# A change to a kernel

A Trainium2 kernel in raw Bass. Each change is traced through the code before it is run; then its result is given, and at the end why.

## The inputs

The reference program's inputs, by name, type and shape:

~~~text
x: float32 [16, 256, 256]
ctx_1024: float32 [16, 256, 256]
L0_xattn_Wq1: float32 [16, 256, 16]
L0_xattn_bq1: float32 [16, 16]
L0_xattn_Wk1: float32 [16, 256, 16]
L0_xattn_bk1: float32 [16, 16]
L0_xattn_Wv1: float32 [16, 256, 16]
L0_xattn_bv1: float32 [16, 16]
L0_xattn_Wo1: float32 [256, 256]
L0_xattn_bo1: float32 [256]
L0_xattn_Wq2: float32 [16, 256, 16]
L0_xattn_bq2: float32 [16, 16]
L0_xattn_Wk2: float32 [16, 256, 16]
L0_xattn_bk2: float32 [16, 16]
L0_xattn_Wv2: float32 [16, 256, 16]
L0_xattn_bv2: float32 [16, 16]
L0_xattn_Wo2: float32 [256, 256]
L0_xattn_bo2: float32 [256]
L0_ffn_W_gate: float32 [256, 8]
L0_ffn_b_gate: float32 [8]
L0_ffn_W1: float32 [8, 256, 256]
L0_ffn_b1: float32 [8, 256]
L0_ffn_W2: float32 [8, 256, 256]
L0_ffn_b2: float32 [8, 256]
~~~

## The kernel

This version passes the check below. Parts that the changes do not touch are left out, as marked.

~~~python
from contextlib import ExitStack
import concourse.bass as bass
from concourse import mybir
F32 = mybir.dt.float32
F32R = mybir.dt.float32r
BF16 = mybir.dt.bfloat16
U32 = mybir.dt.uint32
ALU = mybir.AluOpType
ACT = mybir.ActivationFunctionType
AX = mybir.AxisListType
P = 128
B = 16
S = 256
D = 256
H = 16
HD = D // H
E = 8
EPS = 1e-5
C2 = D // P
HALF = H // 2
HI, LO = 0, 1
# ... lines 22 to 25 left out
DMA_INC = 16
FILL_DMAS = 2 * len(BLOCKS)
SMALL = 8
WQ1, WK1, WV1, WQO, WK2, WV2, WO2 = range(7)
BQ1, BK1, BQ2, BK2, BO1, B1 = 0, 2, 4, 6, 8, 10
NBCOL = B1 + 2 * E
# ... lines 32 to 46 stand in the diff
def per(name):
    return PER_SEQUENCE.get(name, 1)
def at(p, k):
    return p[0] + k, p[1] + k
def exists(p):
    return 0 <= p[1] < B
def unit_before(layer, p):
    near, far = (("B", at(p, -2)), ("A", at(p, -1))) if layer == "A" else (("A", at(p, 1)), ("B", at(p, -1)))
    return near if exists(near[1]) else far if exists(far[1]) else None
def job_before(n, j):
    for back in range(1, 4 * len(JOBS)):
        turn, place = divmod(n - 2 * back, len(JOBS))
        _, _, name, off, number = JOBS[place]
        p = at(j, turn + off)
        if exists(p):
            return name, p, number
        if j[1] + turn < -1:
            return None
    return None
# ... lines 66 to 80 stand in the diff
    with ctx:
        def sb(name, shape, dt):
            return ctx.enter_context(nc.sbuf_tensor(name, shape, dt))
        def sem(name):
            return ctx.enter_context(nc.semaphore(name))
        w_att = sb("w_att", [P, 7, 2, C2, D], F32R)
        w_up = sb("w_up", [P, E, 2, C2, D], F32R)
        w_down = sb("w_down", [P, E, 2, C2, D], F32R)
        wg_raw = sb("wg_raw", [P, C2, E], F32)
        wg_sb = sb("wg_sb", [P, 2, C2, E], F32R)
        bias = sb("bias", [P, NBCOL], F32)
        rows = sb("rows", [P, 3, D], F32)
        bg_sb = sb("bg_sb", [P, E], F32)
        b2_sb = sb("b2_sb", [E, D], F32)
        cst = sb("cst", [P, NCONST], F32)
        stack = {c: sb(f"stack{c}", [P, HALF, 2, S], F32R) for c in "AB"}
        staging = sb("staging", [P, 4, C2, S], F32R)
        val = {c: sb(f"val{c}", [P, 2, H, 2 * HD], F32) for c in "AB"}
        act_t = sb("act_t", [P, 2, C2, S], F32R)
        h_t = sb("h_t", [P, 2, C2, S], F32R)
        o_t = sb("o_t", [P, 2, C2, S], F32R)
        ctx_raw = sb("ctx_raw", [P, C2, S], F32)
        prob = sb("prob", [P, HALF, 2 * S], F32)
        hid = sb("hid", [P, 2, 2, C2, S], F32R)
# ... lines 105 to 110 stand in the diff
        mx = {c: sb(f"mx{c}", [P, 2, H], F32) for c in "AB"}
        mrow = sb("mrow", [HALF, S], F32R)
        rden = sb("rden", [P, H], F32)
        stats = sb("stats", [P, 2, 6], F32)
        mv = sb("mv", [P, 2, 2], F32)
        rstd = sb("rstd", [P, 2], F32)
        gate = sb("gate", [P, 2, E], F32)
        top = sb("top", [P, 2, E], F32)
        top_at = sb("top_at", [P, 2, E], U32)
        top_f = sb("top_f", [P, 2, E], F32)
        first = sb("first", [P, 2, E], F32)
        second = sb("second", [P, 2, E], F32)
        wexp = sb("wexp", [P, 2, E], F32)
        wexp_t = sb("wexp_t", [E, S], F32)
# ... lines 125 to 134 left out
        raw_lo = sem("raw_lo")
# ... lines 136 to 142 left out
        ctx_loaded = sem("ctx_loaded")
        out_stored = sem("out_stored")
        ln1 = sem("ln1")
        ln2 = sem("ln2")
        ctx_split = sem("ctx_split")
        res_ready = sem("res_ready")
        acc_ready = sem("acc_ready")
        y_added = sem("y_added")
        gate_step = sem("gate_step")
        relu_done = sem("relu_done")
        hid_hi = sem("hid_hi")
        hid_lo = sem("hid_lo")
# ... lines 155 to 160 left out
        masked = sem("masked")
        av_done = {c: sem(f"av_done{c}") for c in "AB"}
        heads_out = {c: sem(f"heads_out{c}") for c in "AB"}
        inverted = {c: sem(f"inverted{c}") for c in "AB"}
# ... lines 165 to 170 stand in the diff
        def alone(engine):
            engine.sem_inc(passed, 1)
        block = ctx.enter_context(nc.Block())
        RAW = [("att", WQ1), ("att", WK1), ("att", WV1), ("att", WK2), ("att", WV2), ("att", WO2)]
        ATT = len(RAW)
        RAW += [(m, e) for e in range(E) for m in ("up", "down")]
        def raw_slot(n):
            return heads[:, 2 * (n % 4):2 * (n % 4) + 2, :]
# ... lines 179 to 181 left out
        def _(sp):
            sp.dma_start(bias[:], bcol).then_inc(small_in, DMA_INC)
            sp.dma_start(cst[:], const).then_inc(small_in, DMA_INC)
            sp.dma_start(rows[:], brow.partition_broadcast(P)).then_inc(small_in, DMA_INC)
            sp.dma_start(bg_sb[:], bg.partition_broadcast(P)).then_inc(small_in, DMA_INC)
            sp.dma_start(b2_sb[:], b2).then_inc(small_in, DMA_INC)
            sp.dma_start(wg_raw[:], wg.rearrange("(c p) e -> p c e", p=P)).then_inc(small_in, DMA_INC)
            sp.dma_start(x_in[:], x[0].rearrange("(t p) d -> p t d", p=P)).then_inc(x_loaded, DMA_INC)
            sp.dma_start(relu[:, 0], watt[7].rearrange("(c p) n -> p c n", p=P)).then_inc(small_in, DMA_INC)
            sp.dma_start(acc[:], watt[WQO].rearrange("(c p) n -> p c n", p=P)).then_inc(small_in, DMA_INC)
            def load_raw(n):
                kind, i = RAW[n]
                src = {"att": watt, "up": w1, "down": w2}[kind][i]
                if n >= 4:
                    sp.wait_ge(raw_lo, n - 3)
                sp.dma_start(raw_slot(n), src.rearrange("(c p) n -> p c n", p=P)).then_inc(raw_in[n % 4], DMA_INC)
            for n in range(ATT + 4):
# ... lines 199 to 208 stand in the diff
                if exists(at(p, -1)):
                    sp.wait_ge(st_done[layer], H * p[0] - HALF * (1 - half))
                for c in range(2):
                    for r, (q, k) in enumerate(BLOCKS):
                        low = (P // 2) * c + HD * r
                        sp.dma_start(
                            stack[layer][low:low + HD, 4 * half:4 * half + 4, :, :].bitcast(F32),
                            staging[(P // 2) * c:(P // 2) * (c + 1), q:k + 1:k - q, half, :].bitcast(F32),
                        ).then_inc(filled[layer, half], DMA_INC)
            def maxima(layer, p, half):
                sp.wait_ge(read["mt" + layer], 2 * p[0] + half + 1)
# ... lines 220 to 226 stand in the diff
                    maxima("A", a, 1)
                if exists(at(j, 2)):
                    sp.wait_ge(done["xt"], j[0] + 2)
                    alone(sp)
                    sp.dma_start(x_in[:], x[j[0] + 2].rearrange("(t p) d -> p t d", p=P)).then_inc(x_loaded, DMA_INC)
                if exists(nxt):
# ... lines 233 to 261 stand in the diff
            for c in "AB":
                nc.gpsimd.memset(val[c][:], 1.0).then_inc(ones_set, 1)
                nc.gpsimd.memset(stack[c][:, :, :, :].bitcast(F32), -1.0).then_inc(ones_set, 1)
            pool.wait_ge(small_in, SMALL * DMA_INC)
            nc.gpsimd.tensor_copy(wg_sb[:, HI], wg_raw[:]).then_inc(wg_split, 1)
            pool.wait_ge(wg_split, 1)
            nc.gpsimd.tensor_tensor(wg_sb[:, LO], wg_raw[:], wg_sb[:, HI], ALU.subtract).then_inc(wg_split, 1)
            def split_context(p):
                pool.wait_ge(ctx_loaded, DMA_INC * (p[0] + 1))
                v1 = at(p, 1) if exists(at(p, 1)) else p
                pool.wait_ge(done["v1"], v1[0] + 1)
                if exists(at(p, -1)):
                    pool.wait_ge(done["v2"], p[0])
                alone(pool)
                nc.gpsimd.tensor_copy(act_t[:, HI], ctx_raw[:]).then_inc(ctx_split, 1)
                pool.wait_ge(ctx_split, 2 * p[0] + 1)
                nc.gpsimd.tensor_tensor(act_t[:, LO], ctx_raw[:], act_t[:, HI], ALU.subtract).then_inc(ctx_split, 1)
            def root(counter, p):
# ... lines 280 to 291 stand in the diff
                            diagonal = prob[:, step % HALF, P:3 * P].rearrange("p (b q) -> p b q", b=2)
                            alone(pool)
                            nc.gpsimd.affine_select(out=diagonal, in_=diagonal, compare_op=ALU.is_ge, fill=0.0, base=0,
# ... lines 295 to 301 stand in the diff
                            pool.wait_ge(res_loaded, DMA_INC * (old[0] + 1))
                            for t in range(2):
                                nc.gpsimd.tensor_tensor(x_res[:, t], x_res[:, t], rows[:, 2], ALU.add).then_inc(res_ready, 1)
                        if (slot, step) == (1, 3) and exists(a):
                            split_context(a)
            iterations(nc.gpsimd, body)
        def mrow_free(engine, name, p, number):
            c = name[-1]
            if number == 1:
                engine.wait_ge(mrow_in[c, 0], DMA_INC * (p[0] + 1))
            else:
                before = unit_before(c, p)
                if before:
                    engine.wait_ge(mrow_in[before[0], 1], DMA_INC * (before[1][0] + 1))
        def o_t_free(engine, layer, p):
            if layer == "A":
                if exists(at(p, -2)):
                    engine.wait_ge(done["wo"], p[0] - 1)
                elif exists(at(p, -1)):
                    engine.wait_ge(done["q2"], p[0])
            elif exists(at(p, 1)):
                engine.wait_ge(done["q2"], p[0] + 2)
            else:
                engine.wait_ge(done["wo"], p[0])
        def staging_free(engine, name, p):
            before = unit_before("A" if name[-1] == "1" else "B", p)
            if before:
                for half in range(2):
                    engine.wait_ge(filled[before[0], half], FILL_DMAS * DMA_INC * (before[1][0] + 1))
        @block.scalar
        def _(act):
            act.wait_ge(small_in, SMALL * DMA_INC)
            def raw_high(n):
                kind, i = RAW[n]
                act.wait_ge(raw_in[n % 4], DMA_INC * (n // 4 + 1))
                nc.scalar.activation(split_to(kind, i, HI), raw_slot(n), ACT.Copy).then_inc(raw_hi, 1)
# ... lines 338 to 353 left out
            def heads_copy(layer, p, half):
# ... lines 355 to 358 left out
                nc.scalar.activation(heads[:, 2 * half:2 * half + 2, :],
                                     o_bank[half][:, :].rearrange("p (g q) -> p g q", g=2), ACT.Copy) \
                    .then_inc(heads_out[layer], 1)
            def evacuate(n, name, p, number):
                g = g_bank[n % 2][:, :].rearrange("p (c s) -> p c s", c=2)
                if name not in high and name not in ("w1", "mtA", "mtB"):
                    return
                act.wait_ge(done[name], count(name, p, number))
                if name in ("xt", "ht"):
                    if name == "xt" and exists(at(p, -2)):
                        act.wait_ge(done["v2"], p[0] - 1)
                    elif name == "xt" and exists(at(p, -1)):
                        act.wait_ge(done["v1"], p[0])
                    if name == "ht" and exists(at(p, -1)):
                        act.wait_ge(done["w1"], E * p[0])
                    nc.scalar.activation((act_t if name == "xt" else h_t)[:, HI], g, ACT.Copy).then_inc(high[name], 1)
                elif name in ("mtA", "mtB"):
                    mrow_free(act, name, p, number)
                    nc.scalar.activation(mrow[:], g_bank[n % 2][0:HALF, 0:S], ACT.Copy).then_inc(read[name], 1)
                elif name in ("otA", "otB"):
# ... lines 379 to 395 stand in the diff
                    for c in range(C2):
# ... lines 397 to 403 stand in the diff
                        if exists(p):
# ... lines 405 to 410 stand in the diff
                            heads_copy("A", a, 0)
                        if (slot, step) == (1, 1) and exists(a):
# ... lines 413 to 422 stand in the diff
            def raw_low(n):
                kind, i = RAW[n]
                dve.wait_ge(raw_hi, n + 1)
                nc.vector.tensor_tensor(split_to(kind, i, LO), raw_slot(n), split_to(kind, i, HI), ALU.subtract) \
                    .then_inc(raw_lo, 1)
            for n in range(ATT):
                raw_low(n)
            dve.wait_ge(folded_hi, 1)
            nc.vector.tensor_tensor(w_att[:, WQO, LO, :, :], g_bank[0][:, :].rearrange("p (c n) -> p c n", c=C2),
# ... lines 432 to 449 stand in the diff
            def row_max(layer, p, h):
                dve.wait_ge(s_done[layer], H * p[0] + h + 1)
                if h % HALF == 0 and exists(at(p, -1)):
                    dve.wait_ge(done["mt" + layer], 2 * p[0] + h // HALF - 1)
                col = HALF * (h // HALF) + 4 * (h % 2) + h % HALF // 2
                s = s_bank[h % 2]
                if layer == "B":
                    nc.vector.tensor_reduce(mx["B"][:, :, col:col + 1], s[:, :].rearrange("p (c k) -> p c k", c=2),
                                            AX.X, ALU.max).then_inc(max_done["B"], 1)
                    return
                alone(dve)
                nc.vector.tensor_tensor_reduce(out=s[:, 0:P], in0=s[:, 0:P], in1=cst[:, CAUSAL + P:CAUSAL + 2 * P],
                                               scale=1.0, scalar=-3e38, op0=ALU.add, op1=ALU.max,
                                               accum_out=mx["A"][:, 0, col:col + 1])
                nc.vector.tensor_tensor_reduce(out=s[:, S:2 * S], in0=s[:, S:2 * S], in1=cst[:, CAUSAL:CAUSAL + 2 * P],
                                               scale=1.0, scalar=-3e38, op0=ALU.add, op1=ALU.max,
# ... lines 466 to 475 stand in the diff
                elif name in ("hdA", "hdB"):
                    layer = name[-1]
                    pairs = g_bank[n % 2][:, :].rearrange("p (h e) -> p h e", h=H)
                    nc.vector.reciprocal(rden[:, :].rearrange("p (h e) -> p h e", e=1), pairs[:, :, HD:HD + 1]) \
# ... lines 480 to 483 left out
                    dve.wait_ge(inverted[layer], count(name, p, number))
                    nc.vector.tensor_tensor(o_tok[:, number, :].rearrange("p (h e) -> p h e", h=H), pairs[:, :, 0:HD],
                                            rden[:, :].rearrange("p (h e) -> p h e", e=1).to_broadcast([P, H, HD]),
                                            ALU.mult).then_inc(read[name], 1)
                elif name in ("otA", "otB"):
                    dve.wait_ge(high[name], count(name, p, number))
                    nc.vector.tensor_tensor(o_t[:, LO, number, :], g[:, 0, :], o_t[:, HI, number, :], ALU.subtract) \
                        .then_inc(read[name], 1)
                elif name in ("v1", "v2"):
                    layer = "A" if name == "v1" else "B"
                    if exists(at(p, -1)):
                        dve.wait_ge(av_done[layer], 4 * p[0])
                    for t in range(2):
                        ins = nc.vector.tensor_tensor(val[layer][:, t, :, 0:HD],
                                                      g[:, t, :].rearrange("p (h e) -> p h e", h=H),
                                                      rows[:, 0 if layer == "A" else 1, :].rearrange("p (h e) -> p h e", h=H),
                                                      ALU.add)
# ... lines 501 to 511 stand in the diff
                    if exists(at(p, -1)):
                        dve.wait_ge(done["bw"], p[0])
                    nc.vector.tensor_copy(wexp_t[:], g_bank[n % 2][0:E, 0:S]).then_inc(read["wt"], 1)
                elif name == "bw":
                    order = y_order.index(("bw", 0))
                    dve.wait_ge(y_added, (E + 1) * p[0] + order)
                    nc.vector.tensor_tensor(acc[:], g, acc[:], ALU.add).then_inc(y_added, 1)
                elif name == "w2":
# ... lines 520 to 528 stand in the diff
                    col, hi, lo = {"q1": (BQ1, QHI, QLO), "k1": (BK1, KHI, KLO),
                                   "q2": (BQ2, QHI, QLO), "k2": (BK2, KHI, KLO)}[name]
                    dve.wait_ge(high[name], 2 * (p[0] + 1))
                    for c in range(C2):
                        ins = nc.vector.scalar_tensor_tensor(out=staging[:, lo, c, :], in0=g[:, c, :],
                                                             scalar=bias[:, col + c:col + c + 1], in1=staging[:, hi, c, :],
                                                             op0=ALU.add, op1=ALU.subtract)
                    ins.then_inc(read[name], 1)
            def gating(n, p):
                g = g_bank[n % 2][:, 0:2 * E].rearrange("p (t e) -> p t e", t=2)
                base = 9 * p[0]
                for t in range(2):
                    nc.vector.tensor_tensor(gate[:, t, :], g[:, t, :], bg_sb[:], ALU.add).then_inc(gate_step, 1)
                dve.wait_ge(gate_step, base + 2)
                alone(dve)
                for t in range(2):
                    nc.vector.max(top[:, t, :], gate[:, t, :]).then_inc(gate_step, 1)
                dve.wait_ge(gate_step, base + 4)
# ... lines 547 to 552 stand in the diff
                for t in range(2):
                    for k, place in enumerate((first, second)):
                        ins = nc.vector.tensor_scalar(place[:, t, :], cst[:, EXPERTS:EXPERTS + E], top_f[:, t, k:k + 1],
                                                      top[:, t, k:k + 1], ALU.is_equal, ALU.mult)
                ins.then_inc(gate_step, 1)
# ... lines 558 to 581 stand in the diff
            for o in range(C2):
                for c in range(C2):
                    last = nc.tensor.matmul(g_bank[0][:, o * D:(o + 1) * D], relu[:, 0, c, o * P:(o + 1) * P], acc[:, c, :],
                                            start=(c == 0), stop=(c == C2 - 1))
            last.then_inc(fold_done, 1)
            for o in range(C2):
                for c in range(C2):
                    last = nc.tensor.matmul(g_bank[1][:, o:o + 1], acc[:, c, o * P:(o + 1) * P],
                                            bias[:, BO1 + c:BO1 + c + 1], start=(c == 0), stop=(c == C2 - 1))
            last.then_inc(fold_done, 1)
            pe.wait_ge(folded, 2)
            pe.wait_ge(raw_lo, ATT)
            pe.wait_ge(wg_split, 2)
            pe.wait_ge(ones_set, 4)
            def product(g, weights, data, weights_stay, width=D):
                still, moving = (weights, data) if weights_stay else (data, weights)
                for o in range(2):
                    for c in range(C2):
                        for a, b in ((HI, HI), (HI, LO), (LO, HI)):
                            last = nc.tensor.matmul(g[:, o * width:(o + 1) * width], still[:, a, c, o * P:(o + 1) * P],
                                                    moving[:, b, c, :], start=(c == 0 and a == b),
                                                    stop=(c == C2 - 1 and a == LO))
                return last
            def transpose_chunks(g, data):
                for t in range(2):
                    for c in range(C2):
                        last = nc.tensor.transpose(g[:, c * S + t * P:c * S + (t + 1) * P],
                                                   data[:, t, c * P:(c + 1) * P], cst[:, IDENT:IDENT + P])
                return last
            def job(n, name, p, number, j):
                g = g_bank[n % 2]
                before = job_before(n, j)
# ... lines 614 to 620 stand in the diff
                        pe.wait_ge(gate_step, 9 * p0[0] + 2)
                    else:
                        pe.wait_ge(read[name0], count(name0, p0, number0))
                if name == "xt":
                    pe.wait_ge(ln1, 8 * (p[0] + 1))
                    last = transpose_chunks(g, x_in)
                elif name == "ht":
                    pe.wait_ge(ln2, 8 * (p[0] + 1))
                    last = transpose_chunks(g, x_res)
                elif name in ("q1", "k1"):
                    pe.wait_ge(read["xt"], p[0] + 1)
                    last = product(g, w_att[:, WQ1 if name == "q1" else WK1], act_t, True)
                elif name == "v1":
                    pe.wait_ge(read["xt"], p[0] + 1)
                    last = product(g, w_att[:, WV1], act_t, False)
                elif name == "k2":
                    pe.wait_ge(ctx_split, 2 * (p[0] + 1))
                    last = product(g, w_att[:, WK2], act_t, True)
                elif name == "v2":
                    pe.wait_ge(ctx_split, 2 * (p[0] + 1))
                    last = product(g, w_att[:, WV2], act_t, False)
                elif name == "q2":
                    pe.wait_ge(read["otA"], 2 * (p[0] + 1))
                    last = product(g, w_att[:, WQO], o_t, True)
                elif name == "wo":
                    pe.wait_ge(read["otB"], 2 * (p[0] + 1))
                    last = product(g, w_att[:, WO2], o_t, False)
                elif name == "gate":
                    pe.wait_ge(read["ht"], p[0] + 1)
                    last = product(g, wg_sb, h_t, False, width=E)
                elif name == "w1":
                    pe.wait_ge(read["ht"], p[0] + 1)
                    if p[1] == 0:
                        pe.wait_ge(raw_lo, ATT + 2 * number + 1)
                    last = product(g, w_up[:, number], h_t, True)
                elif name == "w2":
                    pe.wait_ge(hid_lo, count("w2", p, number))
                    if p[1] == 0:
                        pe.wait_ge(raw_lo, ATT + 2 * number + 2)
                    last = product(g, w_down[:, number], hid[:, number % 2], False)
                elif name in ("hdA", "hdB"):
                    pe.wait_ge(heads_out[name[-1]], count(name, p, number))
                    for t in range(2):
                        for k in range(2):
                            last = nc.tensor.transpose(g[:, (2 * t + k) * P:(2 * t + k + 1) * P],
                                                       heads[:, 2 * number + k, t * P:(t + 1) * P],
                                                       cst[:, IDENT:IDENT + P])
                elif name in ("otA", "otB"):
                    pe.wait_ge(read["hd" + name[-1]], count(name, p, number))
# ... lines 670 to 672 left out
                elif name == "wt":
                    pe.wait_ge(gate_step, 9 * (p[0] + 1))
                    for t in range(2):
                        last = nc.tensor.transpose(g[0:E, t * P:(t + 1) * P], wexp[:, t, :], cst[:, IDENT:IDENT + P])
                elif name == "bw":
                    pe.wait_ge(read["wt"], p[0] + 1)
# ... lines 679 to 681 left out
                else:
                    layer = name[-1]
                    pe.wait_ge(max_done[layer], H * p[0] + HALF * (number + 1))
                    for t in range(2):
                        last = nc.tensor.transpose(g[0:HALF, t * P:(t + 1) * P],
# ... lines 687 to 694 stand in the diff
                if h >= 2:
                    pe.wait_ge(max_done[layer], H * p[0] + h - 1)
                else:
                    before = unit_before(layer, p)
# ... lines 699 to 706 left out
            def shifted(layer, p, h):
                if h % HALF == 0:
                    pe.wait_ge(mrow_in[layer, h // HALF], DMA_INC * (p[0] + 1))
# ... lines 710 to 722 left out
            def values(layer, p, group):
                ready = masked if layer == "A" else exp_done["B"]
                pe.wait_ge(ready, H * p[0] + 4 * group + 4)
                if group == 0:
                    pe.wait_ge(read["v1" if layer == "A" else "v2"], p[0] + 1)
# ... lines 728 to 732 left out
                base = S * (group % 2)
                for c in range(2):
                    for i in range(4):
                        h = 4 * group + i
                        if layer == "A":
                            src = prob[:, h % HALF, S:2 * S] if c == 0 else prob[:, h % HALF, P:S]
                            lo = base + P * c
                        else:
                            src = prob[:, h % HALF, S * c:S * (c + 1)]
                            lo = base
                        last = nc.tensor.matmul(o[32 * i:32 * i + 32, lo:base + S], val[layer][:, c, h, :], src,
# ... lines 744 to 750 stand in the diff
                    last_unit = ("B", old) if slot == 0 else ("A", a)
                    for step in range(H):
                        if exists(s_unit[1]):
                            scores(*s_unit, step)
                        if exists(t_unit[1]):
                            shifted(*t_unit, step)
                        for n, name, p, number in steps_of(slot, step, j):
                            job(n, name, p, number, j)
                        if step == 1 and exists(last_unit[1]):
                            values(*last_unit, 3)
                        if step in (5, 9, 13) and exists(t_unit[1]):
                            values(*t_unit, (step - 5) // 4)
            iterations(nc.tensor, body)
# ... lines 764 to 785 left out
    before = np.arange(P)[:, None] >= np.arange(P)[None, :]
# ... lines 787 to 800 left out
~~~

## The check

Each version is built for the chip and then run in the instruction-level simulator with its race detector on. The run must end, and the outputs must be finite and agree with the reference within bounds. A version can fail by a data race, a semaphore race, a deadlock, NaN or inf, wrong values, a read of memory that it has not written, or a refusal by the build. The simulator fills memory that was never written with NaN and refuses most reads of bytes that still belong to an earlier tile. The race detector takes semaphore waits and drains, with what follows from them, as order. Queue order serves between TensorE's matmuls and transposes, except in the row-tile case below; on another engine it does not order a compute instruction's write after an earlier compute instruction's read, whatever the distance. It also counts as data races, when nothing orders them, two engines on one PSUM bank and 32-partition quadrant, reads included; two matmuls from different row tiles of one tiling mode into one bank and quadrant; and two Pool instructions in which different Q7 cores both read or both write the same 16 partitions, the cores being counted from each operand's start partition. A wait on an engine's compute instruction covers its earlier compute instructions. Most reads of SBUF or PSUM bytes last written under another tensor's name are refused, padding included.

## Change 1, to the kernel above

~~~diff
--- before.py
+++ after.py
@@ -32,15 +32,14 @@
 IDENT, CAUSAL, EXPERTS, POWER = 0, P, 3 * P, 3 * P + E
 NCONST = POWER + 2
 JOBS = [
-    (0, 0, "v2", -1, 0), (0, 1, "mtA", 0, 1), (0, 2, "xt", 1, 0), (0, 3, "hdB", -2, 1), (0, 4, "q1", 1, 0),
-    (0, 5, "otB", -2, 1), (0, 5, "k1", 1, 0), (0, 6, "wo", -2, 0), (0, 9, "mtB", -1, 0), (0, 9, "ht", -2, 0),
-    (0, 10, "hdA", 0, 0), (0, 10, "gate", -2, 0), (0, 11, "w1", -2, 0), (0, 12, "otA", 0, 0), (0, 12, "w1", -2, 1),
-    (0, 13, "w2", -2, 0), (0, 14, "w1", -2, 2), (0, 15, "w2", -2, 1),
-    (1, 0, "w1", -2, 3), (1, 1, "mtB", -1, 1), (1, 1, "w2", -2, 2), (1, 2, "v1", 1, 0), (1, 3, "hdA", 0, 1),
-    (1, 3, "w1", -2, 4), (1, 4, "w2", -2, 3), (1, 5, "otA", 0, 1), (1, 5, "w1", -2, 5), (1, 6, "q2", 0, 0),
-    (1, 7, "w2", -2, 4), (1, 8, "k2", 0, 0), (1, 9, "mtA", 1, 0), (1, 9, "w1", -2, 6), (1, 10, "hdB", -1, 0),
-    (1, 10, "w2", -2, 5), (1, 11, "w1", -2, 7), (1, 12, "otB", -1, 0), (1, 12, "w2", -2, 6), (1, 13, "wt", -2, 0),
-    (1, 14, "bw", -2, 0), (1, 15, "w2", -2, 7),
+    (0, 0, "w2", -3, 5), (0, 1, "mtA", 0, 1), (0, 2, "v2", -1, 0), (0, 3, "hdB", -2, 1), (0, 3, "w1", -3, 7),
+    (0, 4, "xt", 1, 0), (0, 4, "w2", -3, 6), (0, 5, "otB", -2, 1), (0, 6, "q1", 1, 0), (0, 7, "wo", -2, 0),
+    (0, 8, "k1", 1, 0), (0, 10, "mtB", -1, 0), (0, 10, "w2", -3, 7), (0, 11, "hdA", 0, 0), (0, 11, "ht", -2, 0),
+    (0, 12, "w1", -2, 0), (0, 13, "otA", 0, 0), (0, 13, "gate", -2, 0), (0, 14, "w1", -2, 1), (0, 15, "w2", -2, 0),
+    (1, 0, "w1", -2, 2), (1, 1, "wt", -2, 0), (1, 2, "mtB", -1, 1), (1, 2, "v1", 1, 0), (1, 3, "hdA", 0, 1),
+    (1, 3, "w2", -2, 1), (1, 4, "w1", -2, 3), (1, 5, "otA", 0, 1), (1, 6, "k2", 0, 0), (1, 7, "w2", -2, 2),
+    (1, 8, "q2", 0, 0), (1, 9, "bw", -2, 0), (1, 10, "mtA", 1, 0), (1, 10, "w1", -2, 4), (1, 11, "hdB", -1, 0),
+    (1, 11, "w2", -2, 3), (1, 12, "w1", -2, 5), (1, 13, "otB", -1, 0), (1, 14, "w2", -2, 4), (1, 15, "w1", -2, 6),
 ]
 PER_SEQUENCE = {"mtA": 2, "mtB": 2, "hdA": 2, "hdB": 2, "otA": 2, "otB": 2, "w1": E, "w2": E}
 NAMES = sorted({job[2] for job in JOBS})
@@ -66,15 +65,12 @@
 def steps_of(slot, step, j):
     return [(n, name, at(j, off), number) for n, (s, t, name, off, number) in enumerate(JOBS)
             if (s, t) == (slot, step) and exists(at(j, off))]
-def iterations(engine, body, after_first=None):
-    body((-1, -1))
-    if after_first:
-        after_first()
-    for j in range(3):
+def iterations(engine, body):
+    for j in range(-1, 4):
         body((j, j))
-    with engine.Fori(3, B - 2) as j:
-        body((j, 7))
-    for j in range(B - 2, B + 2):
+    with engine.Fori(4, B - 2) as j:
+        body((j, 8))
+    for j in range(B - 2, B + 3):
         body((j, j))
 def build(nc, x, ctxT, watt, w1, w2, wg, bcol, brow, bg, b2, const, out):
     ctx = ExitStack()
@@ -105,6 +101,7 @@
         relu = sb("relu", [P, 2, C2, S], F32)
         heads = sb("heads", [P, 8, S], F32)
         o_tok = heads[:, 4:6, :]
+        res2 = heads[:, 6:8, :]
         x_in = sb("x_in", [P, 2, D], F32)
         x_res = sb("x_res", [P, 2, D], F32)
         acc = sb("acc", [P, 2, D], F32)
@@ -165,6 +162,9 @@
         done = {n: sem(f"{n}_done") for n in NAMES}
         high = {n: sem(f"{n}_high") for n in ("xt", "ht", "q1", "k1", "q2", "k2", "otA", "otB")}
         read = {n: sem(f"{n}_read") for n in NAMES}
+        y_order = [(name, number) for off in (-2, -3) for _, _, name, o, number in JOBS
+                   if o == off and name in ("w2", "bw")]
+        y_place = {y: n + 1 for n, y in enumerate(y_order)}
         def count(name, p, number):
             return per(name) * p[0] + (number + 1)
         passed = sem("passed")
@@ -199,10 +199,6 @@
                 load_raw(n)
                 if n == 1:
                     sp.dma_start(ctx_raw[:], ctxT[0].rearrange("(c p) s -> p c s", p=P)).then_inc(ctx_loaded, DMA_INC)
-            def experts_weights():
-                for n in range(ATT + 4, len(RAW)):
-                    load_raw(n)
-                sp.wait_ge(raw_lo, len(RAW))
             def fill(layer, p, half):
                 for name in ("q1", "k1") if layer == "A" else ("q2", "k2"):
                     sp.wait_ge(read[name], p[0] + 1)
@@ -220,7 +216,7 @@
                 sp.dma_start(stack[layer][STACK:STACK + P // 2 + 1:P // 2, 4 * half:4 * half + 4, 0, :].bitcast(F32),
                              mrow[:].bitcast(F32)).then_inc(mrow_in[layer, half], DMA_INC)
             def body(j):
-                a, b, nxt, old = at(j, 0), at(j, -1), at(j, 1), at(j, -2)
+                a, b, nxt, old, oldest = (at(j, k) for k in (0, -1, 1, -2, -3))
                 if exists(b):
                     fill("B", b, 1)
                 if exists(a):
@@ -233,29 +229,35 @@
                     fill("A", nxt, 0)
                 if exists(b):
                     maxima("B", b, 0)
+                if exists(oldest):
+                    sp.wait_ge(y_added, (E + 1) * (oldest[0] + 1))
+                    alone(sp)
+                    sp.dma_start(out[oldest[0]].rearrange("(t p) d -> p t d", p=P), acc[:]).then_inc(out_stored, DMA_INC)
                 if exists(b):
                     if exists(old):
                         sp.wait_ge(done["ht"], old[0] + 1)
                     alone(sp)
                     sp.dma_start(x_res[:], x[b[0]].rearrange("(t p) d -> p t d", p=P)).then_inc(res_loaded, DMA_INC)
+                if exists(nxt):
+                    fill("A", nxt, 1)
+                if j[1] == -1:
+                    for n in range(ATT + 4, ATT + 12):
+                        load_raw(n)
                 if exists(b):
                     maxima("B", b, 1)
-                if exists(nxt):
-                    fill("A", nxt, 1)
-                if exists(nxt):
-                    if exists(a):
-                        sp.wait_ge(ctx_split, 2 * (a[0] + 1))
-                        alone(sp)
-                        sp.dma_start(ctx_raw[:], ctxT[nxt[0]].rearrange("(c p) s -> p c s", p=P)).then_inc(ctx_loaded, DMA_INC)
+                if exists(nxt) and exists(a):
+                    sp.wait_ge(ctx_split, 2 * (a[0] + 1))
+                    alone(sp)
+                    sp.dma_start(ctx_raw[:], ctxT[nxt[0]].rearrange("(c p) s -> p c s", p=P)).then_inc(ctx_loaded, DMA_INC)
                 if exists(a):
                     fill("B", a, 0)
                 if exists(nxt):
                     maxima("A", nxt, 0)
-                if exists(old):
-                    sp.wait_ge(y_added, (E + 1) * (old[0] + 1))
-                    alone(sp)
-                    sp.dma_start(out[old[0]].rearrange("(t p) d -> p t d", p=P), acc[:]).then_inc(out_stored, DMA_INC)
-            iterations(nc.sync, body, experts_weights)
+                if j[1] == -1:
+                    for n in range(ATT + 12, len(RAW)):
+                        load_raw(n)
+                    sp.wait_ge(raw_lo, len(RAW))
+            iterations(nc.sync, body)
             sp.wait_ge(out_stored, DMA_INC * B)
         @block.gpsimd
         def _(pool):
@@ -280,12 +282,12 @@
                 pool.wait_ge(counter, 8 * p[0] + 5)
                 nc.gpsimd.tensor_tensor(rstd[:], rstd[:], cst[:, POWER:POWER + 2], ALU.pow).then_inc(counter, 1)
             def body(j):
-                a, b, nxt, old = at(j, 0), at(j, -1), at(j, 1), at(j, -2)
+                a, b, nxt, old = (at(j, k) for k in (0, -1, 1, -2))
                 for slot in range(2):
                     for step in range(H):
                         if (slot, step) == (0, 0) and exists(nxt):
                             root(ln1, nxt)
-                        if (slot, step) == (0, 6) and exists(old):
+                        if (slot, step) == (0, 8) and exists(old):
                             root(ln2, old)
                         if slot == 0 and exists(a):
                             pool.wait_ge(exp_done["A"], H * a[0] + step + 1)
@@ -295,7 +297,7 @@
                                                     pattern=[[0, 2], [1, P]], channel_multiplier=-1).then_inc(masked, 1)
                         for n, name, p, number in steps_of(slot, step, j):
                             if name == "w1":
-                                pool.wait_ge(hid_hi, 2 * count("w1", p, number))
+                                pool.wait_ge(hid_hi, count("w1", p, number))
                                 nc.gpsimd.tensor_tensor(hid[:, number % 2, LO], relu[:, number % 2], hid[:, number % 2, HI],
                                                         ALU.subtract).then_inc(hid_lo, 1)
                         if (slot, step) == (0, 4) and exists(old):
@@ -379,17 +381,10 @@
                     o_t_free(act, name[-1], p)
                     nc.scalar.activation(o_t[:, HI, number, :], g[:, 0, :], ACT.Copy).then_inc(high[name], 1)
                 elif name == "w1":
-                    if number >= 2 or exists(at(p, -1)):
-                        act.wait_ge(hid_lo, E * p[0] + number - 1)
-                    for c in range(C2):
-                        nc.scalar.activation(relu[:, number % 2, c, :], g[:, c, :], ACT.Relu,
-                                             bias=bias[:, B1 + 2 * number + c:B1 + 2 * number + c + 1]).then_inc(relu_done, 1)
+                    act.wait_ge(relu_done, 2 * count("w1", p, number))
                     if number >= 2 or exists(at(p, -1)):
                         act.wait_ge(done["w2"], E * p[0] + number - 1)
-                    for c in range(C2):
-                        ins = nc.scalar.activation(hid[:, number % 2, HI, c, :], g[:, c, :], ACT.Relu,
-                                                   bias=bias[:, B1 + 2 * number + c:B1 + 2 * number + c + 1])
-                        ins.then_inc(hid_hi, 1)
+                    nc.scalar.activation(hid[:, number % 2, HI], relu[:, number % 2], ACT.Copy).then_inc(hid_hi, 1)
                 else:
                     col, place = {"q1": (BQ1, QHI), "k1": (BK1, KHI), "q2": (BQ2, QHI), "k2": (BK2, KHI)}[name]
                     staging_free(act, name, p)
@@ -397,7 +392,7 @@
                         nc.scalar.activation(staging[:, place, c, :], g[:, c, :], ACT.Identity,
                                              bias=bias[:, col + c:col + c + 1]).then_inc(high[name], 1)
             def body(j):
-                a, b, nxt, old = at(j, 0), at(j, -1), at(j, 1), at(j, -2)
+                a, b, nxt, old = (at(j, k) for k in (0, -1, 1, -2))
                 for slot in range(2):
                     layer, p = ("A", a) if slot == 0 else ("B", b)
                     for step in range(H):
@@ -405,6 +400,8 @@
                             exponent(layer, p, step)
                         for job in steps_of(slot, step, j):
                             evacuate(*job)
+                        if slot == 1 and j[1] == -1:
+                            raw_high(ATT + step)
                         if (slot, step) == (0, 1) and exists(old):
                             heads_copy("B", old, 1)
                         if (slot, step) == (0, 9) and exists(a):
@@ -413,10 +410,7 @@
                             heads_copy("A", a, 1)
                         if (slot, step) == (1, 9) and exists(b):
                             heads_copy("B", b, 0)
-            def experts_weights():
-                for n in range(ATT, len(RAW)):
-                    raw_high(n)
-            iterations(nc.scalar, body, experts_weights)
+            iterations(nc.scalar, body)
         @block.vector
         def _(dve):
             dve.wait_ge(small_in, SMALL * DMA_INC)
@@ -432,18 +426,18 @@
                                     w_att[:, WQO, HI, :, :], ALU.subtract).then_inc(folded, 1)
             dve.wait_ge(fold_done, 2)
             nc.vector.tensor_tensor(bias[:, BQ2:BQ2 + 2], g_bank[1][:, 0:2], bias[:, BQ2:BQ2 + 2], ALU.add).then_inc(folded, 1)
-            def normalise(src, dst, counter, p):
-                base = 8 * p[0]
+            def ln_stats(src, counter, p):
                 for t in range(2):
                     nc.vector.bn_stats(stats[:, t, :], src[:, t, :]).then_inc(counter, 1)
-                dve.wait_ge(counter, base + 2)
+            def ln_variance(counter, p):
+                dve.wait_ge(counter, 8 * p[0] + 2)
                 alone(dve)
                 for t in range(2):
                     nc.vector.bn_aggr(mv[:, t, :], stats[:, t, :]).then_inc(counter, 1)
-                dve.wait_ge(counter, base + 4)
+                dve.wait_ge(counter, 8 * p[0] + 4)
                 nc.vector.tensor_scalar(rstd[:, :], mv[:, :, 1], EPS, None, ALU.add).then_inc(counter, 1)
-                dve.wait_ge(counter, base + 5)
-                dve.wait_ge(counter, base + 6)
+            def ln_normalise(src, dst, counter, p):
+                dve.wait_ge(counter, 8 * p[0] + 6)
                 for t in range(2):
                     nc.vector.tensor_scalar(dst[:, t, :], src[:, t, :], mv[:, t, 0:1], rstd[:, t:t + 1],
                                             ALU.subtract, ALU.mult).then_inc(counter, 1)
@@ -466,10 +460,17 @@
                                                accum_out=mx["A"][:, 1, col:col + 1]).then_inc(max_done["A"], 1)
             def evacuate(n, name, p, number):
                 g = g_bank[n % 2][:, :].rearrange("p (c s) -> p c s", c=2)
-                if name in ("w1", "mtA", "mtB"):
+                if name in ("mtA", "mtB"):
                     return
                 dve.wait_ge(done[name], count(name, p, number))
-                if name in ("xt", "ht"):
+                if name == "w1":
+                    if number >= 2 or exists(at(p, -1)):
+                        dve.wait_ge(hid_lo, E * p[0] + number - 1)
+                    for c in range(C2):
+                        nc.vector.tensor_scalar(relu[:, number % 2, c, :], g[:, c, :],
+                                                bias[:, B1 + 2 * number + c:B1 + 2 * number + c + 1], 0.0,
+                                                ALU.add, ALU.max).then_inc(relu_done, 1)
+                elif name in ("xt", "ht"):
                     dve.wait_ge(high[name], p[0] + 1)
                     t = act_t if name == "xt" else h_t
                     nc.vector.tensor_tensor(t[:, LO], g, t[:, HI], ALU.subtract).then_inc(read[name], 1)
@@ -501,11 +502,9 @@
                     ins.then_inc(read[name], 1)
                 elif name == "wo":
                     dve.wait_ge(res_ready, 2 * (p[0] + 1))
-                    if exists(at(p, -1)):
-                        dve.wait_ge(out_stored, DMA_INC * p[0])
-                    nc.vector.tensor_tensor(acc[:], g, x_res[:], ALU.add).then_inc(read["wo"], 1)
+                    nc.vector.tensor_tensor(res2, g, x_res[:], ALU.add).then_inc(read["wo"], 1)
                     dve.wait_ge(read["wo"], p[0] + 1)
-                    normalise(acc, x_norm2, ln2, p)
+                    ln_stats(res2, ln2, p)
                 elif name == "gate":
                     gating(n, p)
                 elif name == "wt":
@@ -520,9 +519,12 @@
                     order = y_order.index(("w2", number))
                     if order or exists(at(p, -1)):
                         dve.wait_ge(y_added, (E + 1) * p[0] + order)
+                    if order == 0 and exists(at(p, -1)):
+                        dve.wait_ge(out_stored, DMA_INC * p[0])
                     for t in range(2):
                         ins = nc.vector.scalar_tensor_tensor(out=acc[:, t, :], in0=g[:, t, :],
-                                                             scalar=wexp[:, t, number:number + 1], in1=acc[:, t, :],
+                                                             scalar=wexp[:, t, number:number + 1],
+                                                             in1=(acc if order else res2)[:, t, :],
                                                              op0=ALU.mult, op1=ALU.add)
                     ins.then_inc(y_added, 1)
                 else:
@@ -547,6 +549,8 @@
                 alone(dve)
                 for t in range(2):
                     nc.vector.max_index(top_at[:, t, :], top[:, t, :], gate[:, t, :]).then_inc(gate_step, 1)
+            def gate_choice(p):
+                base = 9 * p[0]
                 dve.wait_ge(gate_step, base + 6)
                 nc.vector.tensor_copy(top_f[:], top_at[:]).then_inc(gate_step, 1)
                 dve.wait_ge(gate_step, base + 7)
@@ -558,24 +562,31 @@
                 dve.wait_ge(gate_step, base + 8)
                 nc.vector.tensor_tensor(wexp[:], first[:], second[:], ALU.add).then_inc(gate_step, 1)
                 dve.wait_ge(gate_step, base + 9)
-            y_order = [(name, number) for _, _, name, _, number in JOBS if name in ("w2", "bw")]
-            x_norm2 = x_res
             def body(j):
-                a, b, nxt, old = at(j, 0), at(j, -1), at(j, 1), at(j, -2)
+                a, b, nxt, old = (at(j, k) for k in (0, -1, 1, -2))
                 for slot in range(2):
                     layer, p = ("B", b) if slot == 0 else ("A", nxt)
                     for step in range(H):
+                        if exists(p):
+                            row_max(layer, p, step)
                         if (slot, step) == (0, 0) and exists(nxt):
                             dve.wait_ge(x_loaded, DMA_INC * (nxt[0] + 1))
-                            normalise(x_in, x_in, ln1, nxt)
-                        if exists(p):
-                            row_max(layer, p, step)
+                            ln_stats(x_in, ln1, nxt)
+                        if (slot, step) == (0, 1) and exists(nxt):
+                            ln_variance(ln1, nxt)
+                        if (slot, step) == (0, 2) and exists(nxt):
+                            ln_normalise(x_in, x_in, ln1, nxt)
+                        if (slot, step) == (0, 8) and exists(old):
+                            ln_variance(ln2, old)
+                        if (slot, step) == (0, 9) and exists(old):
+                            ln_normalise(res2, x_res, ln2, old)
+                        if (slot, step) == (0, 14) and exists(old):
+                            gate_choice(old)
                         for job in steps_of(slot, step, j):
                             evacuate(*job)
-            def experts_weights():
-                for n in range(ATT, len(RAW)):
-                    raw_low(n)
-            iterations(nc.vector, body, experts_weights)
+                        if slot == 1 and j[1] == -1:
+                            raw_low(ATT + step)
+            iterations(nc.vector, body)
         @block.tensor
         def _(pe):
             pe.wait_ge(small_in, SMALL * DMA_INC)
@@ -614,7 +625,7 @@
                 if before:
                     name0, p0, number0 = before
                     if name0 == "w1":
-                        pe.wait_ge(hid_hi, 2 * count("w1", p0, number0))
+                        pe.wait_ge(relu_done, 2 * count("w1", p0, number0))
                     elif name0 in ("w2", "bw"):
                         pe.wait_ge(y_added, (E + 1) * p0[0] + y_place[(name0, number0)])
                     elif name0 == "gate":
@@ -687,8 +698,6 @@
                                                    mx[layer][:, t, HALF * number:HALF * (number + 1)],
                                                    cst[:, IDENT:IDENT + P])
                 last.then_inc(done[name], 1)
-            y_jobs = [(name, number) for _, _, name, _, number in JOBS if name in ("w2", "bw")]
-            y_place = {y: n + 1 for n, y in enumerate(y_jobs)}
             def scores(layer, p, h):
                 if h % HALF == 0:
                     pe.wait_ge(filled[layer, h // HALF], FILL_DMAS * DMA_INC * (p[0] + 1))
@@ -744,7 +753,7 @@
                                                 start=(c == 0), stop=(c == 1), skip_group_check=True)
                 last.then_inc(av_done[layer], 1)
             def body(j):
-                a, b, nxt, old = at(j, 0), at(j, -1), at(j, 1), at(j, -2)
+                a, b, nxt, old = (at(j, k) for k in (0, -1, 1, -2))
                 for slot in range(2):
                     s_unit = ("B", b) if slot == 0 else ("A", nxt)
                     t_unit = ("A", a) if slot == 0 else ("B", b)
~~~

### Trace

1. Hunks.
- `JOBS` is reordered: 40 jobs, bank `n % 2`, with `w2` 5, 6, 7 and `w1` 7 at offset -3.
- `iterations`: static j -1..3, `Fori(4, 14)` as `(j, 8)`, static 14..18; `after_first` goes.
- `res2 = heads[:, 6:8, :]` is new.
- `y_order` and `y_place` are shared and sorted by offset.
- SP: raw loads 10..21 move into j=-1, the store moves to `oldest`, and `fill("A", nxt, 1)` comes earlier.
- Pool: `root(ln2)` moves to (0,8); the `hid_hi` count halves.
- ACT: `w1` becomes one Copy from `relu`; `raw_high` moves into slot 1.
- DVE: `normalise` is split in three, and `gating` in two. The `w1` relu moves here, `wo` writes `res2`, and `w2` gains the `out_stored` wait.
- PE: the bank release after `w1` uses `relu_done`.

2. Do the loop bounds match `exists`? At j=4, `oldest`=1 and `at(oldest,-1)`=0 exist. `job_before` with turn -1 and offset -3 gives 0, which exists too. At j=13, `at(j,2)`=15 exists. At j=18, `oldest`=15 gives the 16th store. The stand-in 8 is true on every dynamic trip.

3. Can j=-1 deadlock? The removed blocks carried `sp.wait_ge(raw_lo, len(RAW))`, which is kept at the end of j=-1.
- `load_raw(10)` needs `raw_lo` 7, DVE (1,0); `load_raw(17)` needs 14, `raw_low(13)` at (1,7).
- DVE's `row_max` A up to h=7 needs `filled` half 0, and both fills are issued before these loads.
- SP then waits on `read["mtA"]` 1, ACT (1,10). ACT first does `raw_high(6..15)`, all loaded in the first batch.
- PE's `mtA` follows `scores(10)`, which needs `max_done` 9 from DVE step 8, behind `raw_low(13)`. That is available.
- `load_raw(18)` needs `raw_lo` 15, from step 8.
No cycle forms.

4. Do the raw slots collide with later uses of `heads`? `raw_slot(19)` is `heads[:, 6:8]`, the bytes of `res2`, under the same tensor name. `res2` is first written by `wo` at j=2. ACT's read is covered by `dve.wait_ge(raw_hi, 20)`. DVE's own read is covered by its later waits on `ln1`.
The waits of `heads_copy` are left out. On the printed lines, SP's `raw_lo` 22 precedes `mrow_in[A,1]`, which PE waits on at (0,8), before the second of the two `values` groups that `heads_copy("A", a, 0)` at (0,9) copies out.

5. `res2` and `acc`. `y_order` is w2 0, 1, 2, bw, w2 3, 4, then 5, 6, 7, which is the issue order for one sequence.
- Order 0 reads `res2`, written at (0,7) behind `dve.wait_ge(read["wo"], p[0] + 1)`. This is the same unnormalised residual that `acc` held before.
- For p=1 (j=3), `w2` 7 of p=0 at (0,10) brings `y_added` to 9. SP stores, and `w2` 0 at (0,15) waits on `out_stored` 16.
- Could SP be stuck ahead of the store? It needs `done["xt"]` (0,4), `read["k1"]` (0,8), `st_done` of step 7 and `read["mtB"]` (0,10), all earlier than (0,15).
- The next `res2` write follows DVE's `y_added` waits for orders 1 and up, which cover the order-0 read.
Both buffers stay ordered, and only one store is in flight on `out_stored`.

6. Are `stats`, `mv` and `rstd` shared safely? `ln1` uses steps 0, 1, 2 and `ln2` uses steps 7, 8, 9, so they do not interleave.
- The `mv` write at step 8 follows `wait_ge(ln2, 8p+2)`, on a DVE instruction later than the step-2 reads. Step 1 of the next trip mirrors this with `ln1`.
- The dropped `base + 5` wait is implied by 8p+6, since Pool's `root` waited on 8p+5.
- The count is still 2+2+1+1+2 = 8.
- Pool's `root(ln1)` at (0,0) blocks until DVE step 1. That step needs `scores(1)` and `w2` 5, whose `hid_lo` came at (1,12) of the previous trip. The waits inside `shifted` are left out.
- `root(ln2)` needs DVE step 8. PE's step-9 `values` needs `masked` only through step 7.
- `x_res` is rewritten at step 9, read by `ht` at (0,11), and reloaded after `done["ht"]`.
None of these waits points forward into a cycle.

7. The new `w1` chain. The DVE `tensor_scalar` has one PSUM input, an fp32 SBUF pointer scalar and an immediate. The Trainium skill, "PSUM — Partial Sum Buffer", allows VectorE one tensor input from PSUM, so the operand set is legal.
- `relu_done` rises by 2 per job, matching `2 * count` on ACT and PE. `hid_hi` rises by 1, matching Pool's wait.
- ACT no longer touches that bank, so one engine reads it.
- The `relu` rewrite waits on `hid_lo` of number-2, and Pool's `hid_hi` wait brings ACT's read under it.
- The `hid` rewrite waits on `w2` number-2: w1 0 (0,12) after w2 6 (0,4); 1 (0,14) after 7 (0,10); 2 (1,0) after 0 (0,15); 3 (1,4) after 1 (1,3); 4 (1,10) after 2 (1,7); 5 (1,12) after 3 (1,11); 6 (1,15) after 4 (1,14); 7 (0,3) after 5 (0,0).
- Each `w2` follows its own `w1`, and `ht` at (0,11) needs `done["w1"]` 8p, reached at (0,3).
Every producer comes first, and the values equal the old relu split.

8. Is `wexp` overwritten early? `gate_choice(old)` writes it at (0,14). The readers for `oldest` sit at steps 0, 4 and 10, under the `gate_step` waits at step 13. PE's `wt` read is under `done["wt"]`. `w2` 0 at (0,15) follows `base + 9`. Nine increments remain, and the weights are intact for both sequences.

9. Reordered attention jobs.
- `act_t`: v2 (0,2), xt (0,4), v1 (1,2), split (1,3), k2 (1,6) satisfy the printed waits.
- `o_t`: wo (0,7) precedes otA (0,13), and q2 (1,8) precedes otB (1,13).
- `staging`: k2 at (1,6) needs `filled[A,1]`, which waits on `st_done` of (0,15).
- `maxima("B", b, 1)` follows mtB (1,2) and is needed at (1,8). The `mrow` order A1, B0, B1, A0 is unchanged.
- `o_tok` and `rden` rewrites follow `done["hd"]`, and PE reached that job after the previous `ot` job's `read` wait.
All of these are met in order.

10. Banks at the tail. At j=18 the jobs n=0, 4, 6, 12 all use bank 0. `job_before` gives w2 5 (`y_place` 7), then w1 7 (`relu_done`), then w2 6 (`y_place` 8). Each increment is issued at an earlier step, so the run drains to `out_stored` 256.

11. Weighing. No fault was found on the printed lines, and no SBUF or PSUM is added. The riskiest new access is the order-0 write of `acc` against the previous store, closed by `dve.wait_ge(out_stored, DMA_INC * p[0])`. Next is `res2` over raw slot 3, closed in step 4. The remaining doubt lies in the omitted waits of `exponent`, `heads_copy` and `shifted`. The forecast is a pass.

Verdict before the run: it passes the check (chance of passing: 82 in 100).

### Result

The version passed the check.

## Why change 1 passed

A near version failed with a data race:

~~~text
PsumBankConflict: PSUM bank conflict (core 0): Activation READ(g_bank1) and the earlier DVE READ(g_bank1) both use PSUM bank 7, partitions 0-31, and nothing orders them: the earlier instruction is DVE instruction #342 and engine Activation is only synchronized with DVE instructions through #339.
[cut]
~~~

From that version to this one:

~~~diff
--- before.py
+++ after.py
@@ -298,6 +298,5 @@
                         for n, name, p, number in steps_of(slot, step, j):
                             if name == "w1":
-                                pool.wait_ge(relu_done, 2 * count("w1", p, number))
-                                pool.wait_ge(hid_hi, 2 * count("w1", p, number))
+                                pool.wait_ge(hid_hi, count("w1", p, number))
                                 nc.gpsimd.tensor_tensor(hid[:, number % 2, LO], relu[:, number % 2], hid[:, number % 2, HI],
                                                         ALU.subtract).then_inc(hid_lo, 1)
@@ -383,10 +382,8 @@
                     nc.scalar.activation(o_t[:, HI, number, :], g[:, 0, :], ACT.Copy).then_inc(high[name], 1)
                 elif name == "w1":
+                    act.wait_ge(relu_done, 2 * count("w1", p, number))
                     if number >= 2 or exists(at(p, -1)):
                         act.wait_ge(done["w2"], E * p[0] + number - 1)
-                    for c in range(C2):
-                        ins = nc.scalar.activation(hid[:, number % 2, HI, c, :], g[:, c, :], ACT.Relu,
-                                                   bias=bias[:, B1 + 2 * number + c:B1 + 2 * number + c + 1])
-                        ins.then_inc(hid_hi, 1)
+                    nc.scalar.activation(hid[:, number % 2, HI], relu[:, number % 2], ACT.Copy).then_inc(hid_hi, 1)
                 else:
                     col, place = {"q1": (BQ1, QHI), "k1": (BK1, KHI), "q2": (BQ2, QHI), "k2": (BK2, KHI)}[name]
@@ -629,5 +626,4 @@
                     name0, p0, number0 = before
                     if name0 == "w1":
-                        pe.wait_ge(hid_hi, 2 * count("w1", p0, number0))
                         pe.wait_ge(relu_done, 2 * count("w1", p0, number0))
                     elif name0 in ("w2", "bw"):
~~~

The easiest place to break was the move of the `w1` relu from ScalarE to VectorE, which gives `g_bank[n % 2]` a new reader. The check counts two engines on one PSUM bank and quadrant as a race, reads included, when nothing orders them. The Trainium skill, "PSUM — Partial Sum Buffer", agrees: a ScalarE read overlapping a VectorE read there raises a collision error on trn2.

In the near version ScalarE still ran `nc.scalar.activation(hid[:, number % 2, HI, c, :], g[:, c, :], ACT.Relu, ...)`, with no `relu_done` wait ahead of it. The message reports an Activation READ and a DVE READ of `g_bank1`, with Activation synchronized only through #339 and the DVE read at #342. The pair is likely the first `w1`, which is n=15 and so uses `g_bank[1]`, the message's PSUM bank 7.

In this version ScalarE leaves the bank alone. It copies `relu[:, number % 2]` out of SBUF behind `act.wait_ge(relu_done, 2 * count("w1", p, number))`, so VectorE is the bank's only reader. PE then reuses the bank behind the same `relu_done` count.

The original kernel was safe because ScalarE did both reads and VectorE returned early for `"w1"`. The chip was not run.

The trace in hindsight. Step 7 decided it: "ACT no longer touches that bank, so one engine reads it", together with the matching `relu_done` and `hid_hi` counts.

Step 4 rested in part on the left-out waits of `heads_copy`. Steps 3, 5, 6 and 9 leaned on left-out lines of `scores`, `shifted`, `exponent` and `values`, and on where `st_done` rises. The pass settles those doubts for the simulator's run, with no deadlock, race or wrong value, and settles nothing about the chip.

To carry over. When a PSUM evacuation moves to another engine or is split between ScalarE and VectorE, list every engine that reads that bank for the job. Either a single engine reads it, or a semaphore wait orders the two reads that share a 32-partition quadrant, and the PE wait that frees the bank must cover every reader.
